# A change to a kernel

A Trainium2 kernel in Tile for eight cores. Each change is traced through the code before it is run; then its result is given, and at the end why.

## The inputs

From the reference program:

~~~python
kernel_name = 'mk_flamingo_gated_d1_seqx_r4_629428'
~~~

The reference program's inputs, by name, type and shape, before any split over the cores:

~~~text
x: bfloat16 [32, 256, 256]
ctx_2048: bfloat16 [32, 77, 512]
g_xattn: bfloat16 [1]
g_ffn: bfloat16 [1]
L0_xattn_w_qkv: bfloat16 [768, 256]
L0_xattn_w_proj: bfloat16 [256, 256]
L0_xattn_b_proj: bfloat16 [256]
L0_ffn_router_gate: bfloat16 [256, 8]
L0_ffn_gate_w: bfloat16 [8, 256, 1024]
L0_ffn_up_w: bfloat16 [8, 256, 1024]
L0_ffn_down_w: bfloat16 [8, 1024, 256]
~~~

## The kernel

This version passes the check below.

~~~python
import concourse.bass as bass
import concourse.tile as tile
from concourse import mybir
BF = mybir.dt.bfloat16
F32 = mybir.dt.float32
I32 = mybir.dt.int32
U32 = mybir.dt.uint32
AF = mybir.ActivationFunctionType
ALU = mybir.AluOpType
AX = mybir.AxisListType
ALL = [list(range(8))]
MESH = ("core_a", "core_b", "hbm")
NB, NQ, NCX, NH = 4, 256, 77, 16
ROW = 129
CAP = 256
OOB = 1 << 20
EXPERT_CAP = 2560
CLAMPED = "DVE clamped the counts to 4..CAP when it wrote them"
FLAG = "only compared with zero"
def input_shard_spec():
    return {"x": (MESH, None, None), "ctx_2048": (MESH, None, None)}
def kernel(tc, ins, outs):
    nc = tc.nc
    x, ctx = ins["x"], ins["ctx_2048"]
    wqkv, wproj, bproj = ins["L0_xattn_w_qkv"], ins["L0_xattn_w_proj"], ins["L0_xattn_b_proj"]
    rgate, gw, uw, dw = ins["L0_ffn_router_gate"], ins["L0_ffn_gate_w"], ins["L0_ffn_up_w"], ins["L0_ffn_down_w"]
    out = outs[0]
    xd = [nc.dram_tensor(f"xd{h}", [8 * 512, ROW], I32) for h in range(2)]
    y2 = [nc.dram_tensor(f"y2{h}", [1024, 256], BF) for h in range(2)]
    from contextlib import ExitStack
    es = ExitStack()
    cs = es.enter_context(tc.tile_pool(name="cs", bufs=1))
    wk = es.enter_context(tc.tile_pool(name="wk", bufs=2))
    psm = es.enter_context(tc.tile_pool(name="psm", bufs=1, space=bass.MemoryType.PSUM))
    prs = ExitStack()
    ats = ExitStack()
    at = ats.enter_context(tc.tile_pool(name="at", bufs=1))
    aw = ats.enter_context(tc.tile_pool(name="aw", bufs=2))
    pr = prs.enter_context(tc.tile_pool(name="pr", bufs=1, side="right"))
    bigs = [psm.tile([128, 2, 512], F32, name=f"bg{i}") for i in range(2)]
    ones_ = [psm.tile([128, 512], F32, name=f"ms{i}") for i in range(4)]
    kinds = {"big": bigs, "sco": ones_[0:2], "misc": ones_[2:4], "m0": ones_[2:3], "m1": ones_[3:4]}
    turn = {k: 0 for k in kinds}
    turn["sg"] = 0
    def take(kind, tiles):
        turn[kind] += 1
        return tiles[turn[kind] % len(tiles)]
    def bigt():
        return take("big", bigs)
    def bank(kind, shape, dt):
        t = take(kind, kinds[kind])[:]
        if dt != F32:
            t = t.bitcast(dt)
        n = 1
        for d in shape[1:]:
            n *= d
        t = t[:, 0:n]
        if len(shape) == 3:
            t = t.rearrange("p (a b) -> p a b", a=shape[1])
        return t
    def misc(shape, dt):
        return bank("misc", shape, dt)
    def sco(shape, dt):
        return bank("sco", shape, dt)
    warm = cs.tile([1, 2], F32, name="warm")
    nc.vector.memset(warm[:], 0.0)
    nc.scalar.activation(warm[:], warm[:], AF.Exp)
    xb = cs.tile([128, 8, 256], BF, name="xb")
    wqn = pr.tile([128, 6, 256], BF, name="wqn")
    wpn = pr.tile([128, 2, 256], BF, name="wpn")
    cx = pr.tile([128, NB, 512], BF, name="cx")
    gb = cs.tile([1, 2], BF, name="gb")
    bp = cs.tile([1, 256], BF, name="bp")
    rg = cs.tile([128, 2, 8], BF, name="rg")
    nc.sync.dma_start(out=xb[:, 0:2], in_=x[0:1].rearrange("b (q p) c -> p (b q) c", p=128))
    nc.scalar.dma_start(out=gb[:, 0:1], in_=ins["g_xattn"][:].unsqueeze(0))
    nc.scalar.dma_start(out=gb[:, 1:2], in_=ins["g_ffn"][:].unsqueeze(0))
    nc.sync.dma_start(out=wqn[:], in_=wqkv[:, :].rearrange("(m p) c -> p m c", p=128))
    nc.sync.dma_start(out=xb[:, 2:8], in_=x[1:4].rearrange("b (q p) c -> p (b q) c", p=128))
    nc.sync.dma_start(out=cx[0:NCX], in_=ctx[:, :, :].rearrange("b s d -> s b d"))
    nc.scalar.dma_start(out=bp[:], in_=bproj[:].unsqueeze(0))
    nc.sync.dma_start(out=wpn[:], in_=wproj[:, :].rearrange("(m p) c -> p m c", p=128))
    nc.scalar.dma_start(out=rg[:], in_=rgate[:, :].rearrange("(k p) e -> p k e", p=128))
    gt = cs.tile([1, 2], F32, name="gt")
    NE = 6
    def load_expert(pool, e):
        g = pool.tile([128, 2, 1024], BF, name=f"wg{e}")
        u = pool.tile([128, 2, 1024], BF, name=f"wu{e}")
        d = pool.tile([128, 8, 256], BF, name=f"wd{e}")
        nc.sync.dma_start(out=g[:], in_=gw[e].rearrange("(k p) i -> p k i", p=128))
        nc.sync.dma_start(out=u[:], in_=uw[e].rearrange("(k p) i -> p k i", p=128))
        nc.sync.dma_start(out=d[:], in_=dw[e].rearrange("(k p) c -> p k c", p=128))
        return g, u, d
    ident = cs.tile([128, 128], BF, name="ident")
    upper = cs.tile([128, 128], BF, name="upper")
    ones = cs.tile([128, 128], BF, name="ones")
    mhalf = cs.tile([128, 8], F32, name="mhalf")
    onef = cs.tile([1, 128], F32, name="onef")
    wqT = pr.tile([128, 2, 4, 4, 32], BF, name="wqT")
    wkT = pr.tile([128, 2, 4, 4, 32], BF, name="wkT")
    nc.vector.memset(wqT[:], 0.0)
    nc.vector.memset(wkT[:], 0.0)
    nc.vector.memset(onef[:], 1.0)
    nc.gpsimd.memset(ones[:], 1.0)
    nc.gpsimd.affine_select(out=ident[:], in_=ones[:], compare_op=ALU.is_equal, fill=0.0, base=0, pattern=[[-1, 128]], channel_multiplier=1)
    nc.gpsimd.memset(mhalf[:], -0.5)
    cp = pr.tile([128, NB, 16, 32], BF, name="cp")
    V = [at.tile([128, 3, 16, 17], BF, name=f"V{b}") for b in range(NB)]
    NMP = 3
    mpad = [at.tile([128, 4, 32], BF, name=f"mpad{i}") for i in range(NMP)]
    oc = cs.tile([128, 4, 1], F32, name="oc")
    x1 = cs.tile([128, 8, 256], F32, name="x1")
    xnT = pr.tile([128, 2, 1024], BF, name="xnT")
    qT = at.tile([128, 4, 1024], BF, name="qT")
    kT = [at.tile([128, 4, 336], BF, name=f"kT{b}") for b in range(NB)]
    wvT = pr.tile([128, 2, 256], BF, name="wvT")
    wpT = at.tile([128, 2, 256], BF, name="wpT")
    tg = cs.tile([128, 2], F32, name="tg")
    def norm_scales(srcs, pool, name):
        n = len(srcs)
        st = pool.tile([128, n, 6], F32, name="st" + name, bufs=1)
        mv = pool.tile([128, n, 2], F32, name="mv" + name, bufs=1)
        for i, s in enumerate(srcs):
            nc.vector.bn_stats(st[:, i], s)
        for i in range(n):
            nc.vector.bn_aggr(mv[:, i], st[:, i])
        nc.vector.tensor_scalar(mv[:, :, 1:2], mv[:, :, 1:2], 1e-5, None, ALU.add)
        nc.gpsimd.tensor_tensor(mv[:, :, 1], mv[:, :, 1], mhalf[:, 0:n], ALU.pow)
        return mv
    def weights(ms):
        for m in ms:
            pt = bank("misc" if m % 4 < 2 else "sco", [128, 2, 128], BF)
            for k in range(2):
                nc.tensor.transpose(pt[:, k], wqn[:, m, k * 128:(k + 1) * 128], ident[:])
            src = pt[:].rearrange("p k (g j d) -> p k g j d", g=2, j=4)
            if m < 2:
                for k in range(2):
                    nc.vector.tensor_scalar(wqT[:, k, 2 * m:2 * m + 2, :, 0:16], src[:, k], 0.25, None, ALU.mult)
            elif m < 4:
                for k in range(2):
                    nc.scalar.copy(wkT[:, k, 2 * (m - 2):2 * (m - 2) + 2, :, 0:16], src[:, k])
            else:
                nc.scalar.copy(wvT[:, :, (m - 4) * 128:(m - 3) * 128], pt[:])
    def weights_proj():
        for m in range(2):
            pt = misc([128, 2, 128], BF)
            for k in range(2):
                nc.tensor.transpose(pt[:, k], wpn[:, m, k * 128:(k + 1) * 128], ident[:])
            nc.scalar.copy(wpT[:, :, m * 128:(m + 1) * 128], pt[:])
    def normed(b):
        pt = bank("misc", [128, 512], BF).rearrange("p (k q n) -> p k q n", k=2, q=2)
        for qt in range(2):
            for k in range(2):
                nc.tensor.transpose(pt[:, k, qt], xns[b, qt][:, k * 128:(k + 1) * 128], ident[:])
        nc.scalar.copy(xnT[:, :, b * 256:(b + 1) * 256].rearrange("p k (q n) -> p k q n", q=2), pt)
    def prep_ctx(b):
        nc.gpsimd.tensor_copy(cp[0:NCX, b, :, 0:16], cx[0:NCX, b, 0:256].rearrange("p (h d) -> p h d", d=16))
        pt = bank("misc", [128, 4, 80], BF)
        for g in range(4):
            nc.tensor.transpose(pt[:, g, 0:NCX], cp[0:NCX, b, 4 * g:4 * g + 4].rearrange("p j d -> p (j d)"), ident[0:NCX, 0:NCX])
        nc.scalar.copy(kT[b][:, :, 256:256 + NCX], pt[:, :, 0:NCX])
        nc.gpsimd.tensor_copy(V[b][0:NCX, 2, :, 0:16], cx[0:NCX, b, 256:512].rearrange("p (h d) -> p h d", d=16))
    def prep_qk(b, w, isk, where):
        tk = slice(b * 256, (b + 1) * 256)
        for a in range(2):
            if where is bigt:
                p = bigt()[:].rearrange("p a n -> p (a n)") if a == 0 else p
                pv = p[:, a * 512:(a + 1) * 512].rearrange("p (g n) -> p g n", g=2)
            else:
                pv = sco([128, 2, 256], F32)
            for gg in range(2):
                for k in range(2):
                    nc.tensor.matmul(pv[:, gg], lhsT=w[:, k, 2 * a + gg].rearrange("p j d -> p (j d)"), rhs=xnT[:, k, tk], start=k == 0, stop=k == 1)
            if where is bigt:
                if a == 0:
                    continue
                pv, gs = p.rearrange("p (g n) -> p g n", g=4), slice(0, 4)
            else:
                gs = slice(2 * a, 2 * a + 2)
            n = gs.stop - gs.start
            if isk:
                nc.vector.tensor_tensor(kT[b][:, gs, 0:256], pv, oc[:, gs].to_broadcast([128, n, 256]), ALU.add)
            else:
                nc.scalar.copy(qT[:, gs, tk], pv)
    def prep_v(b):
        p = sco([128, 2, 256], F32)
        for qt in range(2):
            for k in range(2):
                nc.tensor.matmul(p[:, qt], lhsT=xnT[:, k, b * 256 + qt * 128:b * 256 + (qt + 1) * 128], rhs=wvT[:, k], start=k == 0, stop=k == 1)
        nc.scalar.copy(V[b][:, 0:2, :, 0:16], p[:].rearrange("p t (h d) -> p t h d", d=16))
    qas, pss, pcs = {}, {}, {}
    def s1(b, qt, u, full=False):
        t = 2 * b + qt
        tok = slice(t * 128, (t + 1) * 128)
        mp = mpad[u % NMP]
        kb = kT[b]
        for jp in range(2):
            ss = [sco([128, 4, NCX], F32) for _ in range(2)]
            for g in range(4):
                for jj in range(2):
                    r = slice(32 * (2 * jp + jj), 32 * (2 * jp + jj) + 32)
                    nc.tensor.matmul(ss[jj][:, g], lhsT=qT[r, g, tok], rhs=kb[r, g, 256:256 + NCX], start=True, stop=True)
            for jj in range(2):
                nc.vector.tensor_reduce(out=mp[:, 2 * jp + jj, 16:20], in_=ss[jj], axis=AX.X, op=ALU.max, negate=True)
                for gp in range(2 if full else 0):
                    sp = sco([128, 2, 256], F32)
                    r = slice(32 * (2 * jp + jj), 32 * (2 * jp + jj) + 32)
                    for gg in range(2):
                        nc.tensor.matmul(sp[:, gg], lhsT=qT[r, 2 * gp + gg, tok], rhs=kb[r, 2 * gp + gg, 0:256], start=True, stop=True)
                    sm = aw.tile([128, 2], BF, name="sm")
                    mg = mp[:, 2 * jp + jj, 16 + 2 * gp:18 + 2 * gp]
                    nc.vector.tensor_reduce(out=sm[:], in_=sp, axis=AX.X, op=ALU.max, negate=True)
                    nc.vector.tensor_tensor(mg, mg, sm[:], ALU.min)
            yield
        mt = bank("m1", [128, 1, 128], F32)
        nc.tensor.matmul(mt[:, 0], lhsT=mp[:].rearrange("p j d -> p (j d)"), rhs=ident[:], start=True, stop=True)
        qa = aw.tile([128, 4, 128], BF, name="qa", bufs=3)
        nc.vector.tensor_tensor(qa[:], mt.to_broadcast([128, 4, 128]), qT[:, :, tok], ALU.add)
        qas[u] = qa
        yield
    def s2(b, qt, u):
        kb, qa = kT[b], qas[u]
        ps = aw.tile([128, 2, 2, 2, 512], BF, name="ps")
        pc = aw.tile([128, 2, 2, 512], BF, name="pc")
        pss[u], pcs[u] = ps, pc
        for jp in range(2):
            rr = [slice(32 * (2 * jp + jj), 32 * (2 * jp + jj) + 32) for jj in range(2)]
            for gp in range(2):
                s = bigt()
                for gg in range(2):
                    for kt in range(2):
                        for jj in range(2):
                            c = (gg * 2 + kt) * 128
                            nc.tensor.matmul(s[:, jj, c:c + 128], lhsT=kb[rr[jj], 2 * gp + gg, kt * 128:(kt + 1) * 128], rhs=qa[rr[jj], 2 * gp + gg, :], start=True, stop=True)
                nc.scalar.activation(ps[:, jp, gp], s[:], AF.Exp)
                yield
            s = bigt()
            for g in range(4):
                for jj in range(2):
                    nc.tensor.matmul(s[0:NCX, jj, g * 128:(g + 1) * 128], lhsT=kb[rr[jj], g, 256:256 + NCX], rhs=qa[rr[jj], g, :], start=True, stop=True)
            nc.scalar.activation(pc[0:NCX, jp], s[0:NCX], AF.Exp)
            yield
    def s3(b, qt, u):
        t = 2 * b + qt
        vb, ps, pc = V[b], pss[u], pcs[u]
        o = bank("m0", [128, 16, 17], F32)
        for g in range(4):
            for j in range(4):
                h = 4 * g + j
                for kt in range(2):
                    c = ((g % 2) * 2 + kt) * 128
                    nc.tensor.matmul(o[:, h], lhsT=ps[:, j // 2, g // 2, j % 2, c:c + 128], rhs=vb[:, kt, h], start=kt == 0, stop=False)
                nc.tensor.matmul(o[:, h], lhsT=pc[0:NCX, j // 2, j % 2, g * 128:(g + 1) * 128], rhs=vb[0:NCX, 2, h], start=False, stop=True)
            if g == 1:
                yield
        rc = rcs[:, u]
        nc.vector.reciprocal(rc, o[:, :, 16:17])
        on = aw.tile([128, 16, 16], BF, name="on")
        nc.vector.tensor_tensor(on[:], o[:, :, 0:16], rc.to_broadcast([128, 16, 16]), ALU.mult)
        yield
        onf = on[:].rearrange("p h d -> p (h d)")
        pt = bank("m0", [128, 2, 128], BF)
        for k in range(2):
            nc.tensor.transpose(pt[:, k], onf[:, k * 128:(k + 1) * 128], ident[:])
        oT = aw.tile([128, 2, 128], BF, name="oT")
        nc.vector.tensor_copy(oT[:], pt[:])
        yield
        pp = bank("m0", [128, 256], F32)
        for k in range(2):
            nc.tensor.matmul(pp[:], lhsT=oT[:, k], rhs=wpT[:, k], start=k == 0, stop=k == 1)
        nc.vector.scalar_tensor_tensor(out=x1[:, t], in0=pp[:], scalar=tg[:, 0:1], in1=x1[:, t], op0=ALU.mult, op1=ALU.add)
        yield
        nc.vector.bn_stats(rst[qt][:, b], x1[:, t])
        nc.vector.bn_aggr(rmv[qt][:, b], rst[qt][:, b])
        nc.vector.tensor_scalar(rmv[qt][:, b, 1:2], rmv[qt][:, b, 1:2], 1e-5, None, ALU.add)
        yield
    rcs = cs.tile([128, 8, 16, 1], F32, name="rcs")
    rst = [cs.tile([128, 4, 6], F32, name=f"rst{h}") for h in range(2)]
    rmv = [cs.tile([128, 4, 2], F32, name=f"rmv{h}") for h in range(2)]
    mall = [cs.tile([128, 4, 2, 8], BF, name=f"mall{h}") for h in range(2)]
    msum = [cs.tile([128, 4, 8], BF, name=f"msum{h}") for h in range(2)]
    cnf = cs.tile([128, 2, 8], F32, name="cnf")
    pack = cs.tile([128, 9, 8], F32, name="pack")
    mx8 = [cs.tile([128, 4, 8], F32, name=f"mx{h}") for h in range(2)]
    SYNC = mybir.DependencyInfo(mybir.DependencyClass.Sync, mybir.DependencyReason.DATA)
    def scatter(done, dst, idx, src, **kw):
        i = nc.gpsimd.indirect_dma_start(out=dst[:, :], out_offset=bass.IndirectOffsetOnAxis(ap=idx, axis=0), in_=src, in_offset=None, **kw).ins
        if done is None:
            return
        for o in done:
            tc.declare_no_dep(i, o, reason="distinct rows")
        done.append(i)
    def after(inst, done):
        for o in done:
            tc.add_manual_dep(inst.ins, o.name, SYNC, reason="scattered rows")
    xdone = [[], []]
    ydone = [[], []]
    def choose(u, kind):
        b, h = units[u]
        mv = rmv[h][:, b]
        nc.gpsimd.tensor_tensor(mv[:, 1:2], mv[:, 1:2], mhalf[:, 0:1], ALU.pow)
        yield
        r0 = rows[h][:, b, 0, 0:128].bitcast(BF)
        nc.vector.tensor_scalar(r0, x1[:, 2 * b + h], mv[:, 0:1], mv[:, 1:2], ALU.subtract, ALU.mult)
        nc.gpsimd.tensor_copy(rows[h][:, b, 1, 0:128], rows[h][:, b, 0, 0:128])
        yield
        yield
        pt = bank(kind, [128, 2, 128], BF)
        for k in range(2):
            nc.tensor.transpose(pt[:, k], r0[:, k * 128:(k + 1) * 128], ident[:])
        xT = wk.tile([128, 2, 128], BF, name="xT")
        nc.vector.tensor_copy(xT[:], pt)
        yield
        yield
        lp = bank(kind, [128, 8], F32)
        for k in range(2):
            nc.tensor.matmul(lp, lhsT=xT[:, k], rhs=rg[:, k], start=k == 0, stop=k == 1)
        lg = wk.tile([128, 8], F32, name="lg")
        nc.vector.tensor_copy(lg[:], lp)
        ix = wk.tile([128, 8], U32, name="ix")
        nc.vector.max(mx8[h][:, b], lg[:])
        nc.vector.max_index(ix[:], mx8[h][:, b], lg[:])
        ixf = wk.tile([128, 2, 1], F32, name="ixf")
        nc.vector.tensor_copy(ixf[:, :, 0], ix[:, 0:2])
        i8 = iota8[:].rearrange("p (a e) -> p a e", a=1).to_broadcast([128, 2, 8])
        nc.vector.tensor_tensor(mall[h][:, b], ixf[:].to_broadcast([128, 2, 8]), i8, ALU.is_equal)
        nc.vector.tensor_tensor(msum[h][:, b], mall[h][:, b, 0], mall[h][:, b, 1], ALU.add)
        yield
    def route(h, done):
        pos = bank("m1", [128, 5, 8], F32)
        for b in range(5):
            if b < 4:
                nc.tensor.matmul(pos[:, b], lhsT=upper[:], rhs=msum[h][:, b], start=True, stop=b == 0)
            for i in range(b):
                nc.tensor.matmul(pos[:, b], lhsT=ones[:], rhs=msum[h][:, i], start=b == 4 and i == 0, stop=i == b - 1)
        pb = wk.tile([128, 4, 1, 8], F32, name="pb")
        i512 = iota512[:].rearrange("p (a e) -> p a e", a=1).to_broadcast([128, 4, 8])
        nc.vector.tensor_tensor(pb[:, :, 0], pos[:, 0:4], i512, ALU.add)
        cf = wk.tile([1, 16], F32, name="cf")
        nc.vector.tensor_copy(cnf[:, h], pos[:, 4])
        nc.vector.tensor_scalar(cf[:, 0:8], pos[0:1, 4], 8.0, float(CAP), ALU.max, ALU.min)
        nc.vector.tensor_scalar(cf[:, 8:16], pos[0:1, 4], 128.0, 252.0, ALU.is_gt, ALU.mult)
        sl = wk.tile([128, 4, 2, 8], F32, name="sl")
        nc.vector.tensor_tensor(sl[:], mall[h][:], pb[:].to_broadcast([128, 4, 2, 8]), ALU.mult)
        of = wk.tile([128, 8], F32, name="of")
        nc.vector.tensor_reduce(out=of[:].rearrange("p (a b) -> p a b", a=4), in_=sl[:], axis=AX.X, op=ALU.add)
        oi = wk.tile([128, 8], U32, name="oi")
        nc.vector.tensor_copy(oi[:], of[:])
        nc.vector.tensor_scalar(cf[:, 8:16], cf[:, 8:16], 4.0, None, ALU.add)
        nc.vector.tensor_copy(cnti[h][:, 0:16], cf[:, 0:16])
        for b in range(4):
            for k in range(2):
                scatter(done, xd[h], oi[:, 2 * b + k:2 * b + k + 1], rows[h][:, b, k])
        yield
        yield from gates(h)
        yield
    cnti = [cs.tile([1, 16], I32, name=f"cnti{h}") for h in range(2)]
    wts = [cs.tile([128, 4, 2], F32, name=f"wts{h}") for h in range(2)]
    def gates(h):
        d = wk.tile([128, 4, 8], F32, name="d")
        nc.vector.tensor_tensor(d[:], mx8[h][:], mx8[h][:, :, 0:1].to_broadcast([128, 4, 8]), ALU.subtract)
        if h:
            nc.gpsimd.tensor_tensor(d[:].rearrange("p a e -> p (a e)"), ebase[:], d[:].rearrange("p a e -> p (a e)"), ALU.pow)
        else:
            nc.scalar.activation(d[:], d[:], AF.Exp)
        for _ in range(14 if h else 0):
            yield
        z = wk.tile([128, 4, 1], F32, name="z")
        nc.vector.tensor_reduce(out=z[:, :, 0], in_=d[:], axis=AX.X, op=ALU.add)
        nc.vector.tensor_scalar(z[:], z[:], 1e-9, 1.0, ALU.mult, ALU.add)
        nc.vector.tensor_tensor(z[:], z[:], d[:, :, 1:2], ALU.add)
        nc.vector.reciprocal(z[:], z[:])
        ga = wk.tile([128, 4, 2, 1], F32, name="ga")
        nc.vector.tensor_tensor(ga[:, :, :, 0], d[:, :, 0:2], z[:].to_broadcast([128, 4, 2]), ALU.mult)
        nc.vector.tensor_scalar(wts[h][:], ga[:, :, :, 0], tg[:, 1:2], None, ALU.mult)
        yield
        ge = wk.tile([128, 4, 2, 8], F32, name="ge")
        nc.vector.tensor_tensor(ge[:], mall[h][:], ga[:].to_broadcast([128, 4, 2, 8]), ALU.mult)
        pk = pack[:, 0:8].rearrange("p (b q) e -> p b q e", q=2)
        nc.vector.tensor_tensor(pk[:, :, h], ge[:, :, 0], ge[:, :, 1], ALU.add)
    gup = [(bigs[0][:, 0], bigs[0][:, 1]), (bigs[1][:, 0], bigs[1][:, 1]), (ones_[0][:], ones_[1][:])]
    turn["gu"] = 0
    items = [(h, e) for h in range(2) for e in range(8)]
    reg = {}
    def counts(h):
        _, npe = nc.values_load_multi_w_load_instructions(cnti[h][0:1, 0:16], engines=[mybir.EngineType.PE], min_val=4, max_val=CAP, skip_runtime_bounds_check_because=CLAMPED)
        _, nact = nc.values_load_multi_w_load_instructions(cnti[h][0:1, 0:8], engines=[mybir.EngineType.Activation], min_val=4, max_val=CAP, skip_runtime_bounds_check_because=CLAMPED)
        reg[h] = npe, nact
    def fetch(i):
        h, e = items[i]
        xr = wk.tile([128, 2, ROW], I32, name="xr", bufs=6)
        ld = nc.sync.dma_start(out=xr[:], in_=xd[h][e * 512:e * 512 + CAP, :].rearrange("(c p) w -> p c w", p=128))
        after(ld, xdone[h])
        xrs[i] = xr
    def turned(i):
        pt = ones_[3][:].bitcast(BF)[:, 0:512].rearrange("p (k n) -> p k n", k=2)
        for c in range(2):
            xrb = xrs[i][:, c, 0:128].bitcast(BF)
            for k in range(2):
                nc.tensor.transpose(pt[:, k, c * 128:(c + 1) * 128], xrb[:, k * 128:(k + 1) * 128], ident[:])
        xT = wk.tile([128, 2, CAP], BF, name="xeT", bufs=2)
        nc.scalar.copy(xT[:], pt)
        xTs[i] = xT
    def gate_up(i, ip):
        h, e = items[i]
        if ip == 0:
            npe, nact = reg[h]
            r = nc.tensor.shape_register((e % 4) * 2), nc.tensor.shape_register((e % 4) * 2 + 1), nc.scalar.shape_register(e % 4)
            nc.tensor.move_shape([r[0], r[1]], [[(1, npe[e])], [(1, npe[8 + e])]])
            nc.scalar.move_shape([r[2]], [[(1, nact[e]), (CAP, 2)]])
            regs[i] = r
            hTs[i] = wk.tile([128, 8, CAP], BF, name="hT")
        r0, r1, ra = regs[i]
        turn["gu"] += 1
        q = turn["gu"] % 3
        xT, hT = xTs[i], hTs[i]
        for s in range(2):
            p = gup[q][s]
            w = W[e][s]
            for ii in range(2):
                ic = 2 * ip + ii
                for k in range(2):
                    o, xx = p[:, ii * CAP:(ii + 1) * CAP], xT[:, k]
                    o, xx = o.shape_from_register(r0), xx.shape_from_register(r0)
                    nc.tensor.matmul(o, lhsT=w[:, k, ic * 128:(ic + 1) * 128], rhs=xx, start=k == 0, stop=k == 1)
        sg = take("sg", sgs)
        nc.scalar.activation(sg[:].shape_from_register(ra), gup[q][0].rearrange("p (a n) -> p a n", a=2).shape_from_register(ra), AF.Silu)
        nc.vector.tensor_tensor(hT[:, 2 * ip:2 * ip + 2], sg[:], gup[q][1].rearrange("p (a n) -> p a n", a=2), ALU.mult)
    def down(i):
        h, e = items[i]
        r1, hT = regs[i][1], hTs[i]
        yp = ones_[2][:].rearrange("p (c n) -> p c n", c=2)
        for c in range(2):
            for ic in range(8):
                o, r = yp[:, c], W[e][2][:, ic]
                if c and i:
                    o, r = o.shape_from_register(r1), r.shape_from_register(r1)
                nc.tensor.matmul(o, lhsT=hT[:, ic, c * 128:(c + 1) * 128], rhs=r, start=ic == 0, stop=ic == 7)
        ys = wk.tile([128, 2, 256], BF, name="ys", bufs=4)
        nc.scalar.copy(ys[:], yp)
        for c in range(2):
            scatter(ydone[h], y2[h], xrs[i][:, c, 128:129].bitcast(U32), ys[:, c], bounds_check=1023, oob_is_err=False)
    xrs, xTs, hTs, regs = {}, {}, {}, {}
    def start_ffn():
        nc.scalar.activation(warm[:], warm[:], AF.Silu)
        counts(0)
        for i in range(4):
            fetch(i)
        turned(0)
    def step(gen):
        if gen is not None:
            next(gen, None)
    def drain(gen):
        for _ in gen:
            pass
    MANUAL = {mybir.EngineType.PE, mybir.EngineType.Activation, mybir.EngineType.DVE}
    mans = ExitStack()
    mans.enter_context(tc.manual_schedule(engines=MANUAL | {mybir.EngineType.Pool}))
    xns = {}
    def normal(b):
        mv = mvs[b]
        for qt in range(2):
            xns[b, qt] = pr.tile([128, 256], BF, name=f"xn{b}{qt}")
            nc.vector.tensor_scalar(xns[b, qt][:], xb[:, 2 * b + qt], mv[:, qt, 0:1], mv[:, qt, 1:2], ALU.subtract, ALU.mult)
    mvs = [norm_scales([xb[:, 0], xb[:, 1]], aw, "0")]
    nc.vector.tensor_reduce(out=oc[:, :, 0], in_=ident[:].rearrange("p (j d) -> p d j", d=32)[:, 16:20], axis=AX.X, op=ALU.add)
    nc.gpsimd.memset(cp[:, :, :, 16:32], 0.0)
    for g in range(4):
        nc.gpsimd.memset(cp[:, :, 4 * g:4 * g + 4, 16 + g:17 + g], 1.0)
    for b in range(NB):
        nc.gpsimd.memset(V[b][:, :, :, 16:17], 1.0)
    for i in range(NMP):
        nc.gpsimd.memset(mpad[i][:], 0.0)
    weights([0, 1])
    normal(0)
    weights([2, 3])
    normed(0)
    mvs.append(norm_scales([xb[:, 2], xb[:, 3]], aw, "1"))
    weights([4, 5])
    prep_qk(0, wqT, 0, bigt)
    mvs.append(norm_scales([xb[:, 4], xb[:, 5]], aw, "2"))
    normal(1)
    prep_qk(0, wkT, 1, bigt)
    mvs.append(norm_scales([xb[:, 6], xb[:, 7]], aw, "3"))
    n1 = s1(0, 0, 0)
    for b in range(NB):
        if b < 3:
            normed(b + 1)
        prep_v(b)
        prep_ctx(b)
        if b == 2:
            step(n1)
        if b < 3:
            prep_qk(b + 1, wqT, 0, bigt)
        if b < 2:
            normal(b + 2)
        if b < 3:
            prep_qk(b + 1, wkT, 1, bigt)
        if b >= 1:
            step(n1)
    nc.gpsimd.affine_select(out=upper[:], in_=ones[:], compare_op=ALU.is_gt, fill=0.0, base=0, pattern=[[1, 128]], channel_multiplier=-1)
    ebase = cs.tile([128, 32], F32, name="ebase")
    nc.gpsimd.memset(ebase[:], 2.718281828459045)
    iota8 = cs.tile([128, 8], F32, name="iota8")
    iota512 = cs.tile([128, 8], F32, name="iota512")
    nc.gpsimd.iota(iota8[:], pattern=[[1, 8]], base=0, channel_multiplier=0, allow_small_or_imprecise_dtypes=True)
    nc.gpsimd.iota(iota512[:], pattern=[[512, 8]], base=0, channel_multiplier=0, allow_small_or_imprecise_dtypes=True)
    blank = cs.tile([128, 2, ROW], I32, name="blank")
    nc.gpsimd.memset(blank[:], 0)
    nc.gpsimd.memset(blank[:, :, 128:129], OOB)
    rows = [cs.tile([128, 4, 2, ROW], I32, name=f"row{h}") for h in range(2)]
    for h in range(2):
        nc.gpsimd.iota(rows[h][:, :, :, 128], pattern=[[256, 4], [128, 2]], base=0, channel_multiplier=1)
    sgs = [cs.tile([128, 2, CAP], BF, name=f"sg{i}") for i in range(3)]
    for t in sgs:
        nc.gpsimd.memset(t[:], 0.0)
    W = [load_expert(cs, e) for e in range(3)]
    def blanks(h, c):
        for e in range(8):
            r = e * 512 + c * CAP
            nc.sync.dma_start(out=xd[h][r:r + CAP, :].rearrange("(c p) w -> p c w", p=128), in_=blank[:])
    blanks(0, 0)
    blanks(1, 0)
    W += [load_expert(cs, e) for e in range(3, NE)]
    units = [(b, h) for h in range(2) for b in range(NB)]
    mans.close()
    mans.enter_context(tc.manual_schedule(engines=MANUAL))
    queue = []
    def pump():
        while queue:
            try:
                next(queue[0])
                return
            except StopIteration:
                queue.pop(0)
    prev = last = None
    for u in range(8):
        if u == 1:
            prs.close()
            wl = es.enter_context(tc.tile_pool(name="wl", bufs=1, side="right", reuse_waits="tile"))
            W += [load_expert(wl, e) for e in range(NE, 8)]
            blanks(0, 1)
            blanks(1, 1)
        f = s2(*units[u], u)
        n1 = s1(*units[u + 1], u + 1) if u < 7 else None
        step(f)
        step(prev)
        step(prev)
        if u >= 2:
            queue.append(choose(u - 2, "sco"))
        if u == 5:
            queue.append(route(0, xdone[0]))
        pump()
        step(n1)
        step(f)
        step(last)
        pump()
        step(f)
        step(n1)
        pump()
        if u == 0:
            nc.scalar.activation(gt[:], gb[:], AF.Tanh)
            tgp = misc([128, 2], F32)
            nc.tensor.matmul(tgp[:], lhsT=onef[:], rhs=gt[:], start=True, stop=True)
            nc.vector.tensor_copy(tg[:], tgp[:])
            tbp = misc([128, 256], F32)
            nc.tensor.matmul(tbp[:], lhsT=ones[0:1, :], rhs=bp[:], start=True, stop=True)
            tgb = cs.tile([128, 256], F32, name="tgb")
            nc.vector.tensor_scalar(tgb[:], tbp[:], tg[:, 0:1], None, ALU.mult)
            for t in range(8):
                nc.gpsimd.tensor_tensor(x1[:, t], xb[:, t], tgb[:], ALU.add)
            weights_proj()
        step(f)
        step(last)
        pump()
        step(f)
        step(n1)
        pump()
        step(f)
        step(last)
        pump()
        prev, last = last, s3(*units[u], u)
    while queue:
        pump()
    start_ffn()
    def combine(h):
        with tc.collective(replica_groups=ALL, shared_outs=[every[h][i][:] for i in range(4)], sems=4) as cc:
            incs = []
            for i in range(4):
                yt = fw.tile([128, 2, 256], BF, name="yt", bufs=4)
                ld = nc.sync.dma_start(out=yt[:], in_=y2[h][i * 256:(i + 1) * 256, :].rearrange("(k p) c -> p k c", p=128))
                after(ld, ydone[h])
                a = fw.tile([128, 256], F32, name="acc")
                fin = fw.tile([128, 256], BF, name="fin", bufs=4)
                nc.vector.scalar_tensor_tensor(out=a[:], in0=yt[:, 0], scalar=wts[h][:, i, 0:1], in1=x1[:, 2 * i + h], op0=ALU.mult, op1=ALU.add)
                nc.vector.scalar_tensor_tensor(out=fin[:], in0=yt[:, 1], scalar=wts[h][:, i, 1:2], in1=a[:], op0=ALU.mult, op1=ALU.add)
                incs.append(cc.remote_dma_broadcast_einops(every[h][i][:], fin[:], remote_sem=cc.sems[i], repeat="R p f -> S p R f"))
            for i in range(4):
                cc.wait_inc(cc.sems[i], incs[i], acquire=[every[h][i][:]])
        for i in range(4):
            nc.sync.dma_start(out=out[:, h * 128:(h + 1) * 128, :].rearrange("(r i) p c -> p r i c", i=4)[:, :, i], in_=every[h][i][:])
    EVERY = [mybir.EngineType.PE, mybir.EngineType.Activation, mybir.EngineType.DVE, mybir.EngineType.Pool, mybir.EngineType.SP]
    fa = cs.tile([128, 1], F32, name="fa")
    fi = [cs.tile([1, 1], I32, name=f"fi{i}") for i in range(2)]
    def flag(i):
        return nc.values_load(fi[i][0:1, 0:1], engines=EVERY, min_val=0, max_val=128, skip_runtime_bounds_check_because=FLAG)
    def overflowed():
        fm = wk.tile([128, 1], F32, name="fm", bufs=1)
        nc.vector.tensor_reduce(out=fm[:], in_=rcs[:].rearrange("p u h o -> p (u h o)"), axis=AX.X, op=ALU.min)
        fb = wk.tile([128, 1], BF, name="fb", bufs=1)
        nc.vector.tensor_scalar(fb[:], fm[:], 1e-30, None, ALU.is_lt)
        yield
        p = bank("m1", [128, 1], F32)
        nc.tensor.matmul(p, lhsT=ones[:], rhs=fb[:], start=True, stop=True)
        nc.vector.tensor_copy(fa[:], p)
        nc.vector.tensor_copy(fi[0][:], p[0:1])
        yield
    def attend_again():
        with tc.If(flag(0) > 0):
            blanks(0, 0)
            blanks(0, 1)
            for t in range(8):
                nc.gpsimd.tensor_tensor(x1[:, t], xb[:, t], tgb[:], ALU.add)
            for u in range(8):
                drain(s1(*units[u], u, full=True))
                drain(s2(*units[u], u))
                drain(s3(*units[u], u))
                drain(choose(u, "m1"))
            drain(route(0, None))
            nc.scalar.activation(warm[:], warm[:], AF.Silu)
    def others():
        c6, c7 = choose(6, "m1"), choose(7, "m1")
        ov = overflowed()
        for gs in ((prev,), (prev, last), (c6, last), (c6,), (last, c6), (c6,), (last, c6), (last, c6), (c7,), (c7,), (c7,), (c7,), (ov, c7), (c7,), (ov,)):
            for g in gs:
                step(g)
            yield
        attend_again()
        yield
        yield from route(1, xdone[1])
    extra = others()
    for i in range(16):
        if i == 8:
            counts(1)
        for ip in range(4):
            gate_up(i, ip)
            if i == 4 and ip == 1:
                ats.close()
                ev = es.enter_context(tc.tile_pool(name="ev", bufs=1, reuse_waits="tile"))
                fw = es.enter_context(tc.tile_pool(name="fw", bufs=2, reuse_waits="tile"))
                every = [[ev.tile([128, 8, 256], BF, name=f"every{h}{i}") for i in range(4)] for h in range(2)]
            if ip == 1 and i:
                down(i - 1)
            if ip == 1 and i + 4 < 16:
                fetch(i + 4)
            if ip == 2 and i + 1 < 16:
                turned(i + 1)
            step(extra)
        if i == 9:
            combine(0)
    down(15)
    mans.close()
    combine(1)
    es.close()
~~~

## The check

Each version is built for the chip and then run in the instruction-level simulator with its race detector on. The run must end, and the outputs must be finite and agree with the reference within bounds. A version can fail by a data race, a semaphore race, a deadlock, NaN or inf, wrong values, a read of memory that it has not written, or a refusal by the build. The simulator fills memory that was never written with NaN and refuses most reads of bytes that still belong to an earlier tile. Tile gives a tile its slot at its first write; tiles of one tag take their slots in the order in which the code first writes them, while other ready work may be reordered; a deadlock over slots is found when the kernel is built. The race detector takes semaphore waits and drains, with what follows from them, as order. Queue order serves between TensorE's matmuls and transposes, except in the row-tile case below; on another engine it does not order a compute instruction's write after an earlier compute instruction's read, whatever the distance. It also counts as data races, when nothing orders them, two engines on one PSUM bank and 32-partition quadrant, reads included; two matmuls from different row tiles of one tiling mode into one bank and quadrant; and two Pool instructions in which different Q7 cores both read or both write the same 16 partitions, the cores being counted from each operand's start partition. A wait on an engine's compute instruction covers its earlier compute instructions. Most reads of SBUF or PSUM bytes last written under another tensor's name are refused, padding included.

## Change 1, to the kernel above

~~~diff
--- before.py
+++ after.py
@@ -16,6 +16,8 @@
 OOB = 1 << 20
 EXPERT_CAP = 2560
 CLAMPED = "DVE clamped the counts to 4..CAP when it wrote them"
+FORCE_A = 0
+FORCE_B = 0
 FLAG = "only compared with zero"
 def input_shard_spec():
     return {"x": (MESH, None, None), "ctx_2048": (MESH, None, None)}
@@ -105,14 +107,24 @@
     nc.gpsimd.affine_select(out=ident[:], in_=ones[:], compare_op=ALU.is_equal, fill=0.0, base=0, pattern=[[-1, 128]], channel_multiplier=1)
     nc.gpsimd.memset(mhalf[:], -0.5)
     cp = pr.tile([128, NB, 16, 32], BF, name="cp")
-    V = [at.tile([128, 3, 16, 17], BF, name=f"V{b}") for b in range(NB)]
+    Va = at.tile([128, NB, 3, 16, 17], BF, name="Va")
+    V = [Va[:, b] for b in range(NB)]
     NMP = 3
     mpad = [at.tile([128, 4, 32], BF, name=f"mpad{i}") for i in range(NMP)]
     oc = cs.tile([128, 4, 1], F32, name="oc")
     x1 = cs.tile([128, 8, 256], F32, name="x1")
     xnT = pr.tile([128, 2, 1024], BF, name="xnT")
     qT = at.tile([128, 4, 1024], BF, name="qT")
-    kT = [at.tile([128, 4, 336], BF, name=f"kT{b}") for b in range(NB)]
+    kTa = at.tile([128, NB, 4, 336], BF, name="kTa")
+    kT = [kTa[:, b] for b in range(NB)]
+    def pick(t, i):
+        if isinstance(i, int):
+            return t[:, i]
+        v = t[:, bass.ds(i, 1)]
+        names = "bcdef"[:len(t.shape) - 2]
+        return v.rearrange("p a " + " ".join(names) + " -> p (a " + names[0] + ") " + " ".join(names[1:]))
+    def tokens(t):
+        return slice(t * 128, (t + 1) * 128) if isinstance(t, int) else bass.ds(t * 128, 128)
     wvT = pr.tile([128, 2, 256], BF, name="wvT")
     wpT = at.tile([128, 2, 256], BF, name="wpT")
     tg = cs.tile([128, 2], F32, name="tg")
@@ -189,24 +201,29 @@
                 nc.tensor.matmul(p[:, qt], lhsT=xnT[:, k, b * 256 + qt * 128:b * 256 + (qt + 1) * 128], rhs=wvT[:, k], start=k == 0, stop=k == 1)
         nc.scalar.copy(V[b][:, 0:2, :, 0:16], p[:].rearrange("p t (h d) -> p t h d", d=16))
     qas, pss, pcs = {}, {}, {}
+    stage = {}
+    def keys(b):
+        return kT[b] if isinstance(b, int) else stage["k"]
     def s1(b, qt, u, full=False):
         t = 2 * b + qt
-        tok = slice(t * 128, (t + 1) * 128)
+        tok = tokens(t)
         mp = mpad[u % NMP]
-        kb = kT[b]
+        kb = keys(b)
+        qt_ = stage["q"] if full else qT[:, :, tok]
         for jp in range(2):
             ss = [sco([128, 4, NCX], F32) for _ in range(2)]
             for g in range(4):
                 for jj in range(2):
                     r = slice(32 * (2 * jp + jj), 32 * (2 * jp + jj) + 32)
-                    nc.tensor.matmul(ss[jj][:, g], lhsT=qT[r, g, tok], rhs=kb[r, g, 256:256 + NCX], start=True, stop=True)
+                    nc.tensor.matmul(ss[jj][:, g], lhsT=qt_[r, g], rhs=kb[r, g, 256:256 + NCX], start=True, stop=True)
             for jj in range(2):
                 nc.vector.tensor_reduce(out=mp[:, 2 * jp + jj, 16:20], in_=ss[jj], axis=AX.X, op=ALU.max, negate=True)
-                for gp in range(2 if full else 0):
+            for jj in range(2 if full else 0):
+                for gp in range(2):
                     sp = sco([128, 2, 256], F32)
                     r = slice(32 * (2 * jp + jj), 32 * (2 * jp + jj) + 32)
                     for gg in range(2):
-                        nc.tensor.matmul(sp[:, gg], lhsT=qT[r, 2 * gp + gg, tok], rhs=kb[r, 2 * gp + gg, 0:256], start=True, stop=True)
+                        nc.tensor.matmul(sp[:, gg], lhsT=qt_[r, 2 * gp + gg], rhs=kb[r, 2 * gp + gg, 0:256], start=True, stop=True)
                     sm = aw.tile([128, 2], BF, name="sm")
                     mg = mp[:, 2 * jp + jj, 16 + 2 * gp:18 + 2 * gp]
                     nc.vector.tensor_reduce(out=sm[:], in_=sp, axis=AX.X, op=ALU.max, negate=True)
@@ -215,11 +232,11 @@
         mt = bank("m1", [128, 1, 128], F32)
         nc.tensor.matmul(mt[:, 0], lhsT=mp[:].rearrange("p j d -> p (j d)"), rhs=ident[:], start=True, stop=True)
         qa = aw.tile([128, 4, 128], BF, name="qa", bufs=3)
-        nc.vector.tensor_tensor(qa[:], mt.to_broadcast([128, 4, 128]), qT[:, :, tok], ALU.add)
+        nc.vector.tensor_tensor(qa[:], mt.to_broadcast([128, 4, 128]), qt_, ALU.add)
         qas[u] = qa
         yield
     def s2(b, qt, u):
-        kb, qa = kT[b], qas[u]
+        kb, qa = keys(b), qas[u]
         ps = aw.tile([128, 2, 2, 2, 512], BF, name="ps")
         pc = aw.tile([128, 2, 2, 512], BF, name="pc")
         pss[u], pcs[u] = ps, pc
@@ -242,7 +259,7 @@
             yield
     def s3(b, qt, u):
         t = 2 * b + qt
-        vb, ps, pc = V[b], pss[u], pcs[u]
+        vb, ps, pc = pick(Va, b), pss[u], pcs[u]
         o = bank("m0", [128, 16, 17], F32)
         for g in range(4):
             for j in range(4):
@@ -253,7 +270,7 @@
                 nc.tensor.matmul(o[:, h], lhsT=pc[0:NCX, j // 2, j % 2, g * 128:(g + 1) * 128], rhs=vb[0:NCX, 2, h], start=False, stop=True)
             if g == 1:
                 yield
-        rc = rcs[:, u]
+        rc = pick(rcs, 4 * qt + b)
         nc.vector.reciprocal(rc, o[:, :, 16:17])
         on = aw.tile([128, 16, 16], BF, name="on")
         nc.vector.tensor_tensor(on[:], o[:, :, 0:16], rc.to_broadcast([128, 16, 16]), ALU.mult)
@@ -268,11 +285,12 @@
         pp = bank("m0", [128, 256], F32)
         for k in range(2):
             nc.tensor.matmul(pp[:], lhsT=oT[:, k], rhs=wpT[:, k], start=k == 0, stop=k == 1)
-        nc.vector.scalar_tensor_tensor(out=x1[:, t], in0=pp[:], scalar=tg[:, 0:1], in1=x1[:, t], op0=ALU.mult, op1=ALU.add)
-        yield
-        nc.vector.bn_stats(rst[qt][:, b], x1[:, t])
-        nc.vector.bn_aggr(rmv[qt][:, b], rst[qt][:, b])
-        nc.vector.tensor_scalar(rmv[qt][:, b, 1:2], rmv[qt][:, b, 1:2], 1e-5, None, ALU.add)
+        nc.vector.scalar_tensor_tensor(out=pick(x1, t), in0=pp[:], scalar=tg[:, 0:1], in1=pick(x1, t), op0=ALU.mult, op1=ALU.add)
+        yield
+        st, mv = pick(rst[qt], b), pick(rmv[qt], b)
+        nc.vector.bn_stats(st, pick(x1, t))
+        nc.vector.bn_aggr(mv, st)
+        nc.vector.tensor_scalar(mv[:, 1:2], mv[:, 1:2], 1e-5, None, ALU.add)
         yield
     rcs = cs.tile([128, 8, 16, 1], F32, name="rcs")
     rst = [cs.tile([128, 4, 6], F32, name=f"rst{h}") for h in range(2)]
@@ -295,14 +313,14 @@
             tc.add_manual_dep(inst.ins, o.name, SYNC, reason="scattered rows")
     xdone = [[], []]
     ydone = [[], []]
-    def choose(u, kind):
-        b, h = units[u]
-        mv = rmv[h][:, b]
+    def choose(b, h, kind):
+        mv = pick(rmv[h], b)
+        row, mx, ma = pick(rows[h], b), pick(mx8[h], b), pick(mall[h], b)
         nc.gpsimd.tensor_tensor(mv[:, 1:2], mv[:, 1:2], mhalf[:, 0:1], ALU.pow)
         yield
-        r0 = rows[h][:, b, 0, 0:128].bitcast(BF)
-        nc.vector.tensor_scalar(r0, x1[:, 2 * b + h], mv[:, 0:1], mv[:, 1:2], ALU.subtract, ALU.mult)
-        nc.gpsimd.tensor_copy(rows[h][:, b, 1, 0:128], rows[h][:, b, 0, 0:128])
+        r0 = row[:, 0, 0:128].bitcast(BF)
+        nc.vector.tensor_scalar(r0, pick(x1, 2 * b + h), mv[:, 0:1], mv[:, 1:2], ALU.subtract, ALU.mult)
+        nc.gpsimd.tensor_copy(row[:, 1, 0:128], row[:, 0, 0:128])
         yield
         yield
         pt = bank(kind, [128, 2, 128], BF)
@@ -318,13 +336,13 @@
         lg = wk.tile([128, 8], F32, name="lg")
         nc.vector.tensor_copy(lg[:], lp)
         ix = wk.tile([128, 8], U32, name="ix")
-        nc.vector.max(mx8[h][:, b], lg[:])
-        nc.vector.max_index(ix[:], mx8[h][:, b], lg[:])
+        nc.vector.max(mx, lg[:])
+        nc.vector.max_index(ix[:], mx, lg[:])
         ixf = wk.tile([128, 2, 1], F32, name="ixf")
         nc.vector.tensor_copy(ixf[:, :, 0], ix[:, 0:2])
         i8 = iota8[:].rearrange("p (a e) -> p a e", a=1).to_broadcast([128, 2, 8])
-        nc.vector.tensor_tensor(mall[h][:, b], ixf[:].to_broadcast([128, 2, 8]), i8, ALU.is_equal)
-        nc.vector.tensor_tensor(msum[h][:, b], mall[h][:, b, 0], mall[h][:, b, 1], ALU.add)
+        nc.vector.tensor_tensor(ma, ixf[:].to_broadcast([128, 2, 8]), i8, ALU.is_equal)
+        nc.vector.tensor_tensor(pick(msum[h], b), ma[:, 0], ma[:, 1], ALU.add)
         yield
     def route(h, done):
         pos = bank("m1", [128, 5, 8], F32)
@@ -363,7 +381,7 @@
             nc.gpsimd.tensor_tensor(d[:].rearrange("p a e -> p (a e)"), ebase[:], d[:].rearrange("p a e -> p (a e)"), ALU.pow)
         else:
             nc.scalar.activation(d[:], d[:], AF.Exp)
-        for _ in range(14 if h else 0):
+        for _ in range(6 if h else 0):
             yield
         z = wk.tile([128, 4, 1], F32, name="z")
         nc.vector.tensor_reduce(out=z[:, :, 0], in_=d[:], axis=AX.X, op=ALU.add)
@@ -547,7 +565,7 @@
         step(prev)
         step(prev)
         if u >= 2:
-            queue.append(choose(u - 2, "sco"))
+            queue.append(choose(*units[u - 2], "sco"))
         if u == 5:
             queue.append(route(0, xdone[0]))
         pump()
@@ -616,20 +634,140 @@
         nc.vector.tensor_copy(fi[0][:], p[0:1])
         yield
     def attend_again():
-        with tc.If(flag(0) > 0):
+        with tc.If(flag(0) > FORCE_A):
             blanks(0, 0)
             blanks(0, 1)
             for t in range(8):
                 nc.gpsimd.tensor_tensor(x1[:, t], xb[:, t], tgb[:], ALU.add)
-            for u in range(8):
-                drain(s1(*units[u], u, full=True))
-                drain(s2(*units[u], u))
-                drain(s3(*units[u], u))
-                drain(choose(u, "m1"))
+            with tc.For_i(0, NB, 1) as b:
+                sg = wk.tile([128, 8, CAP], BF, name="hT")[:].rearrange("p a n -> p (a n)")
+                stage["k"] = sg[:, 0:1344].rearrange("p (g n) -> p g n", g=4)
+                stage["q"] = sg[:, 1344:1856].rearrange("p (g n) -> p g n", g=4)
+                nc.vector.tensor_copy(stage["k"][:, :, 0:256 + NCX], pick(kTa, b)[:, :, 0:256 + NCX])
+                for h in range(2):
+                    nc.vector.tensor_copy(stage["q"], qT[:, :, tokens(2 * b + h)])
+                    drain(s1(b, h, h, full=True))
+                    drain(s2(b, h, h))
+                    drain(s3(b, h, h))
+                    drain(choose(b, h, "m1"))
             drain(route(0, None))
             nc.scalar.activation(warm[:], warm[:], AF.Silu)
+    def gather():
+        nc.vector.tensor_tensor(pack[:, 8], cnf[:, 0], cnf[:, 1], ALU.add)
+        gall = fw.tile([128, 8, 72], F32, name="gall", bufs=1)
+        with tc.collective(replica_groups=ALL, shared_outs=[gall[:]], sems=1) as cc:
+            inc = cc.remote_dma_broadcast_einops(gall[:], pack[:].rearrange("p t e -> p (t e)"), remote_sem=cc.sems[0], repeat="R p f -> S p R f")
+            cc.wait_inc(cc.sems[0], inc, acquire=[gall[:]])
+        shared["gall"] = gall
+    def exceeded():
+        gall = shared["gall"]
+        cg = wk.tile([128, 8], F32, name="cg", bufs=1)
+        nc.vector.tensor_reduce(out=cg[:], in_=gall[:, :, 64:72].rearrange("p r e -> p e r"), axis=AX.X, op=ALU.add)
+        cm = wk.tile([128, 2], F32, name="cm", bufs=1)
+        nc.vector.tensor_reduce(out=cm[:, 0:1], in_=cg[:], axis=AX.X, op=ALU.max)
+        nc.vector.tensor_reduce(out=cm[:, 1:2], in_=cnf[:].rearrange("p h e -> p (h e)"), axis=AX.X, op=ALU.max)
+        nc.vector.scalar_tensor_tensor(out=fa[:], in0=cm[:, 0:1], scalar=float(EXPERT_CAP), in1=fa[:], op0=ALU.is_gt, op1=ALU.add)
+        nc.vector.scalar_tensor_tensor(out=fa[:], in0=cm[:, 1:2], scalar=float(CAP), in1=fa[:], op0=ALU.is_gt, op1=ALU.add)
+        nc.vector.tensor_copy(fi[1][:], fa[0:1])
+    def drop():
+        wide = [128, 64, 8]
+        def over(t):
+            return t.rearrange("p (a e) -> p a e", a=1).to_broadcast(wide)
+        def temp(name, dt=F32):
+            return fw.tile(wide, dt, name=name, bufs=1)
+        def small(name, dt=F32):
+            return fw.tile([128, 8], dt, name=name, bufs=1)
+        G, M = temp("dG"), temp("dM", BF)
+        nc.vector.tensor_copy(G[:].rearrange("p (r t) e -> p r (t e)", r=8), shared["gall"][:, :, 0:64])
+        T, bit, cand, add = small("dT", I32), small("dbit", I32), small("dcand", I32), small("dadd", I32)
+        cnt, bitf = small("dcnt"), small("dbitf")
+        nc.vector.memset(T[:], 0)
+        nc.vector.memset(bit[:], 1 << 29)
+        def total():
+            nc.tensor.matmul(ones_[3][:], lhsT=ones[:], rhs=M[:].rearrange("p a e -> p (a e)"), start=True, stop=True)
+            nc.vector.tensor_reduce(out=cnt[:], in_=ones_[3][:].rearrange("p (a e) -> p e a", e=8), axis=AX.X, op=ALU.add)
+        with tc.For_i(0, 30, 1):
+            nc.vector.tensor_tensor(cand[:], T[:], bit[:], ALU.bitwise_or)
+            nc.vector.tensor_tensor(M[:], G[:], over(cand[:].bitcast(F32)), ALU.is_ge)
+            total()
+            nc.vector.tensor_copy(bitf[:], bit[:])
+            nc.vector.scalar_tensor_tensor(out=add[:], in0=cnt[:], scalar=EXPERT_CAP - 0.5, in1=bitf[:], op0=ALU.is_gt, op1=ALU.mult)
+            nc.vector.tensor_tensor(T[:], T[:], add[:], ALU.bitwise_or)
+            nc.vector.tensor_scalar(bit[:], bit[:], 1, None, ALU.logical_shift_right)
+        last_ = over(T[:].bitcast(F32))
+        keep, lt, a0, a1 = temp("dkeep"), temp("dlt"), temp("da0"), temp("da1")
+        nc.vector.tensor_tensor(M[:], G[:], last_, ALU.is_gt)
+        total()
+        nc.vector.tensor_copy(keep[:], M[:])
+        rem = small("drem")
+        nc.vector.tensor_scalar(rem[:], cnt[:], -1.0, float(EXPERT_CAP), ALU.mult, ALU.add)
+        nc.vector.tensor_tensor(M[:], G[:], last_, ALU.is_equal)
+        total()
+        pre = ones_[2][:]
+        nc.tensor.matmul(pre, lhsT=upper[:], rhs=M[:].rearrange("p a e -> p (a e)"), start=True, stop=True)
+        tile_ = ones_[3][:].rearrange("p (a e) -> p a e", e=8)
+        nc.vector.tensor_copy(a0[:], tile_)
+        for s in (1, 2, 4, 8, 16, 32):
+            nc.vector.tensor_copy(a1[:, 0:s], a0[:, 0:s])
+            nc.vector.tensor_tensor(a1[:, s:64], a0[:, s:64], a0[:, 0:64 - s], ALU.add)
+            a0, a1 = a1, a0
+        nc.vector.tensor_tensor(a0[:], a0[:], tile_, ALU.subtract)
+        nc.vector.tensor_tensor(a0[:], a0[:], pre.rearrange("p (a e) -> p a e", e=8), ALU.add)
+        nc.vector.tensor_tensor(lt[:], a0[:], over(rem[:]), ALU.is_lt)
+        nc.vector.tensor_tensor(lt[:], lt[:], M[:], ALU.mult)
+        nc.vector.tensor_tensor(keep[:], keep[:], lt[:], ALU.add)
+        own = fw.tile([128, 4, 2, 1, 8], F32, name="down_", bufs=1)
+        pid = nc.vector.partition_id()
+        nc.vector.tensor_copy(own[:].rearrange("p b q o e -> p (b q o) e"), keep[:, bass.ds(pid * 8, 8), :])
+        for h in range(2):
+            kk = fw.tile([128, 4, 2, 8], F32, name="dkk", bufs=1)
+            kw = fw.tile([128, 4, 2], F32, name="dkw", bufs=1)
+            nc.vector.tensor_tensor(kk[:], mall[h][:], own[:, :, h].to_broadcast([128, 4, 2, 8]), ALU.mult)
+            nc.vector.tensor_reduce(out=kw[:], in_=kk[:], axis=AX.X, op=ALU.add)
+            nc.vector.tensor_tensor(wts[h][:], wts[h][:], kw[:], ALU.mult)
+    def experts_again():
+        with tc.If(flag(1) > FORCE_B):
+            drop()
+            with tc.For_i(0, 8, 1) as e:
+                wgs, wus, wds = (every[1][i] for i in range(3))
+                views = [t[:].rearrange("p a b -> p (a b)") for t in (wgs, wus, wds)]
+                g, u = (v.rearrange("p (k i) -> p k i", k=2) for v in views[0:2])
+                d = views[2].rearrange("p (k c) -> p k c", k=8)
+                nc.sync.dma_start(out=g, in_=gw[bass.ds(e, 1)].rearrange("o (k p) i -> p (o k) i", p=128))
+                nc.sync.dma_start(out=u, in_=uw[bass.ds(e, 1)].rearrange("o (k p) i -> p (o k) i", p=128))
+                nc.sync.dma_start(out=d, in_=dw[bass.ds(e, 1)].rearrange("o (k p) c -> p (o k) c", p=128))
+                for h in range(2):
+                    for r in range(2):
+                        xr = fw.tile([128, 2, ROW], I32, name="xr2", bufs=1)
+                        nc.sync.dma_start(out=xr[:], in_=xd[h][bass.ds(e * 512 + r * CAP, CAP), :].rearrange("(c p) w -> p c w", p=128))
+                        pt = ones_[3][:].bitcast(BF)[:, 0:512].rearrange("p (k n) -> p k n", k=2)
+                        for c in range(2):
+                            for k in range(2):
+                                nc.tensor.transpose(pt[:, k, c * 128:(c + 1) * 128], xr[:, c, 0:128].bitcast(BF)[:, k * 128:(k + 1) * 128], ident[:])
+                        xT = fw.tile([128, 2, CAP], BF, name="xT2", bufs=1)
+                        hT = every[1][3]
+                        sg = fw.tile([128, 2, CAP], BF, name="sg2", bufs=1)
+                        nc.scalar.copy(xT[:], pt)
+                        for ip in range(4):
+                            for p, w in zip(gup[ip % 2], (g, u)):
+                                for ii in range(2):
+                                    ic = 2 * ip + ii
+                                    for k in range(2):
+                                        nc.tensor.matmul(p[:, ii * CAP:(ii + 1) * CAP], lhsT=w[:, k, ic * 128:(ic + 1) * 128], rhs=xT[:, k], start=k == 0, stop=k == 1)
+                            p = [t.rearrange("p (a n) -> p a n", a=2) for t in gup[ip % 2]]
+                            nc.scalar.activation(sg[:], p[0], AF.Silu)
+                            nc.vector.tensor_tensor(hT[:, 2 * ip:2 * ip + 2], sg[:], p[1], ALU.mult)
+                        yp = ones_[2][:].rearrange("p (c n) -> p c n", c=2)
+                        for c in range(2):
+                            for ic in range(8):
+                                nc.tensor.matmul(yp[:, c], lhsT=hT[:, ic, c * 128:(c + 1) * 128], rhs=d[:, ic], start=ic == 0, stop=ic == 7)
+                        ys = fw.tile([128, 2, 256], BF, name="ys2", bufs=1)
+                        nc.scalar.copy(ys[:], yp)
+                        for c in range(2):
+                            scatter(None, y2[h], xr[:, c, 128:129].bitcast(U32), ys[:, c], bounds_check=1023, oob_is_err=False)
+    shared = {}
     def others():
-        c6, c7 = choose(6, "m1"), choose(7, "m1")
+        c6, c7 = choose(*units[6], "m1"), choose(*units[7], "m1")
         ov = overflowed()
         for gs in ((prev,), (prev, last), (c6, last), (c6,), (last, c6), (c6,), (last, c6), (last, c6), (c7,), (c7,), (c7,), (c7,), (ov, c7), (c7,), (ov,)):
             for g in gs:
@@ -638,6 +776,12 @@
         attend_again()
         yield
         yield from route(1, xdone[1])
+        gather()
+        yield
+        for _ in range(5):
+            yield
+        exceeded()
+        yield
     extra = others()
     for i in range(16):
         if i == 8:
@@ -657,6 +801,7 @@
                 turned(i + 1)
             step(extra)
         if i == 9:
+            experts_again()
             combine(0)
     down(15)
     mans.close()
~~~

### Trace

1. Hunks in order.
- Constants `FORCE_A`, `FORCE_B`, both 0.
- `V` and `kT` become views of `Va` [128,4,3,16,17] and `kTa` [128,4,4,336]; helpers `pick` and `tokens` are added.
- `s1`, `s2`, `s3` take indices through helpers, and `s1` splits its full-path loop.
- `choose` takes (b, h).
- `gates` waits 6 yields instead of 14.
- `attend_again` becomes a `For_i` with keys and queries staged in a `wk` tile of tag `hT`.
- `gather` (collective into `gall`), `exceeded` (writes `fi[1]`), `drop` and `experts_again` are added, the latter two using `every[1]`, the `ones_` and `bigs` banks and new `fw` tags.
- `others` gains seven yields; `experts_again()` stands before `combine(0)`.

2. Merged tiles. `Va[:, b]` has per-partition size 3*16*17*2 = 1632 B, times four 6528 B, as before; `kTa` is 4*2688 = 10752 B. The writers `V[b][:, 0:2, :, 0:16]`, `V[b][0:NCX, 2, ...]` and the memset of column 16 cover what `s3` reads through `pick(Va, b)`. For an int, `pick` is `t[:, i]`, the same bytes. Same name, same ranges: closed.

3. `pick` with a loop index. For `rcs` [128,8,16,1], `names` is "bc", so [128,1,16,1] becomes [128,16,1], matching `o[:, :, 16:17]`. For `x1`, "p a b -> p (a b)" gives [128,256]. For `Va`, the result is [128,3,16,17]. The index `4 * qt + b` equals u, because `units` lists b inside h: u=0 gives 0, u=5 is (1,1) and gives 5, u=7 is (3,1) and gives 7. Every dynamic offset is on a free dimension, so dim 0 still supplies the partitions.

4. The loop split in `s1`. Does `sp` overwrite unreduced scores? With two `sco` banks, `ss[0]` and `ss[1]` hold both. The new order reduces both before either `sp` is taken. Row tiles: jj=0 writes `sp` into one bank and then the other; jj=1 writes them again, but only after the DVE reduce of each, which itself waited for the jj=0 matmuls. The order runs through a semaphore, so the row-tile collision does not arise. `mg` is updated after its first reduce, on DVE under Tile's tracking.

5. Staged tile. `sg` holds 8*256 = 2048 elements; keys use 0:1344, queries 1344:1856. The copy writes columns 0:333 of each group; reads stop at 256+77 = 333. Slot question: at step 16 (i=3, ip=3) `hTs[3]` is live and `hTs[2]` was read by `down(2)` at ip=1, so a slot is free. `hTs[4]` may at worst wait for `down(3)`. PE reaches `down(3)` after `gate_up(4,1)`, whose `gup` set is one of three and was consumed earlier, so no cycle forms.

6. Step count, numbered 4i+ip+1. Fifteen steps of `gs`; 16 is `attend_again`; 17 runs `route(1)` through its scatters (i=4, ip=0). `fetch(8)` at i=4, ip=1 therefore sees a filled `xdone[1]`. `ats.close()` comes at the same ip=1, after step 16, the last use of `at` and `aw`. Steps 18 to 23 are the six yields; 24 writes `wts[1]`; 25 writes `pack` for h=1; 26 (i=6, ip=1) is `gather`; 27 to 31 idle; 32 (i=7, ip=3) is `exceeded`. `fw` is opened before step 18, and `experts_again` follows i=9, so `shared["gall"]` and `fi[1]` exist. Shortening the yields changes when DVE waits for the Pool power.

7. New data that always runs. `pk[:, :, h]` covers rows h, h+2, h+4, h+6 of `pack`; both halves plus `pack[:, 8]` fill all 72 words. `cnf` is written by both routes. `gall` [128,8,72] matches eight copies of [128,72] under `repeat="R p f -> S p R f"`; the eight ranks fill it and `wait_inc(..., acquire=[gall[:]])` precedes its reads. Could a remote write land while a peer still uses old `aw` bytes? `gall` is declared in `shared_outs`, the mechanism that already guards `every`, and the tile takes its slot in a pool with tile waits. The signal itself is inside `tc.collective`, not printed.

8. `exceeded`. Reduces go to F32, `fa` was fully written in `overflowed` (step 15), and `fi[1]` is a DVE copy to int32. All operands are SBUF at partition 0. `flag(1)` reads `fi[1]` as `flag(0)` read `fi[0]`. Its value may reach 130 against `max_val=128`, but only comparison with zero matters. With no overflow and counts within 256 and 2560, both conditions are false and neither body executes; they must still build. Mean counts are 128 per half and 2048 in total, so crossing needs a strong skew.

9. Legality of the conditional bodies. DVE takes at most one PSUM tensor: `a0 - tile_` and `a0 + pre` each have one. Bitwise and shift operands are int32; the matmul of `M` is bf16 into a 512-column bank; `bit` through fp32 is a power of two, exact. DMAs use SBUF and DRAM with `o` of size one. `every[1]` views are 2048 elements, matching gate, up and down weights. `hT` is [128,8,256]. PSUM at i=9: `turned(10)` was copied at ip=2, `down(8)` was evacuated, and the `gup` sets have been read, so `ones_` and `bigs` carry nothing live. Items 10 to 15 later rewrite only `y2[1]`, with values for the same rows.

10. Space looks near the limit, so bytes at 32 B granularity. `cs`: six experts 73728, remaining tiles 29952, total 103680. `wk`: 23936. `wl`: 24576. `ev`: 8*4096 = 32768. `fw`: yt, acc, fin 8192; `gall` 2304; dG 2048, dM 1024, four more wide 8192; seven small 224; down_, dkk, dkw 544; xr2 1056, xT2, sg2, ys2 3072; total 26656. The sum is 211616. The Trainium skill's SBUF page gives 224 KiB less 16 KiB of scratch, about 208 KiB. It fits by about 1,200 B. The earlier phase: 103680+23936+27264+30144+25600 = 210624, which also fits.

11. Neighbours of `combine`. `combine(1)` reuses `every[1]` after the conditional scratch use; it is the same tiles under the same names, with `shared_outs` naming them. `combine(0)` loads `y2[0]` after `ydone[0]`, full since `down(7)` at i=8. No wait was removed by the diff.

12. Weighing: no certain fault emerged. The riskiest new access is the peers' write into `gall` over memory freed by `at` and `aw`, closed by `shared_outs=[gall[:]]` and `cc.wait_inc(cc.sems[0], inc, acquire=[gall[:]])`. The remaining doubt is the narrow space margin and the build of the large conditional loops. A pass is the forecast.

Verdict before the run: it passes the check (chance of passing: 71 in 100).

### Result

The version passed the check.

## Why change 1 passed

A near version read memory that it had not written, or went out of bounds:

~~~text
concourse.bass_interp.WorkerFailure: Worker process crashed during simulation: 1 (exit code 1), 2 (exit code 1), 3 (exit code 1), 4 (exit code 1), 5 (exit code 1), 6 (exit code 1), 7 (exit code 1), 8 (exit code 1)
Worker 1 raised RuntimeError: Attempt to read data for sbuf tensor fi1_1827 (id: 180) accessed memory that's uninitialized
(The other workers' errors are in this exception's `raised`, and on stderr.)
~~~

From that version to this one:

~~~diff
--- before.py
+++ after.py
@@ -382,5 +382,5 @@
         else:
             nc.scalar.activation(d[:], d[:], AF.Exp)
-        for _ in range(14 if h else 0):
+        for _ in range(6 if h else 0):
             yield
         z = wk.tile([128, 4, 1], F32, name="z")
@@ -779,5 +779,5 @@
         gather()
         yield
-        for _ in range(6):
+        for _ in range(5):
             yield
         exceeded()
~~~

The fragile place is the order in which `others()` writes `fi[1]` and `flag(1)` reads it. `experts_again()` is called after the `ip` loop of i=9, when `step(extra)` has run 40 times.

Fifteen steps run the `gs` tuples, step 16 is `attend_again()`, and step 17 runs `route(1)` through its scatters. With N yields in `gates`, `wts[1]` comes at step 18+N and `pack` at 19+N. `gather()` is at 20+N, and with M idle yields `exceeded()` falls at 21+N+M.

Here N=6 from `for _ in range(6 if h else 0):` and M=5, so `nc.vector.tensor_copy(fi[1][:], fa[0:1])` is traced at step 32 (i=7, ip=3), eight steps before the read. Tile then orders the load after that write.

The near version had N=14 and M=6, giving step 41 (i=10, ip=0). The load was traced before any write of `fi[1]`, and the message names `fi1_1827` as uninitialized; the only read of `fi[1]` in the printed code is the load in `flag(1)`. The deciding rule, from the code and the message, is that for most reads, this load included, a tile must be written earlier in the traced order than it is read. By count, N=14 with M=5 would land exactly on step 40; that is not run.

On a chip. No chip run of this version is shown, and a pass in the simulator leaves that open.

The trace in hindsight. The forecast was right. Step 6 decided it: it numbers steps as 4i+ip+1, puts `exceeded` at 32, and sets that against `experts_again` after i=9, which its numbering makes step 40; those numbers recount correctly. Step 12 ranked `gall` as the riskiest access, while the near version broke on `fi[1]`, which step 6 had closed.

Step 9 is false in "Items 10 to 15 later rewrite only `y2[1]`": `down(9)` is also issued after `experts_again`, at i=10, so the items are 9 to 15. The sum in step 10 recounts to 211616.

Step 7 rested on unprinted signalling inside `tc.collective`. Step 12 is wrong to count `cc.wait_inc` among what closes the peers' write over freed memory: that call makes this core's later accesses to `gall` wait for the announced count, and it does not hold back the peers' write into `gall`. The pass settles the space and build doubts of step 12 and, for the simulator, the `gall` write. The bodies under both `If`s were not shown to run.

To carry over. When a change spreads a producer over generator yields and reads its result at a fixed point of the driving loop, count the steps to the producer's write and compare them with the steps taken before the read.
